# A change to a kernel

A Trainium2 kernel in raw Bass. Each change is traced through the code before it is run; then its result is given, and at the end why.

## The inputs

From the reference program:

~~~python
kernel_name = 'mk_macaron_d1_jaxref_r8_5e2197'
~~~

The reference program's inputs, by name, type and shape:

~~~text
L0_attn_x: float32 [2, 512, 256]
L0_attn_wq: float32 [2048, 256]
L0_attn_wk: float32 [512, 256]
L0_attn_wv: float32 [512, 256]
L0_attn_wo: float32 [256, 2048]
L0_ffn_gate_w: float32 [32, 256]
L0_ffn_Wg: float32 [32, 256, 96]
L0_ffn_Wu: float32 [32, 256, 96]
L0_ffn_Wd: float32 [32, 96, 256]
L0_ffn_cWg: float32 [16, 256, 128]
L0_ffn_cWu: float32 [16, 256, 128]
L0_ffn_cWd: float32 [16, 128, 256]
~~~

## The kernel

This version passes the check below. Parts that the changes do not touch are left out, as marked.

~~~python
import numpy as np
import concourse.bass as bass
from concourse import mybir
from contextlib import ExitStack
P = 128
B, S, D = 2, 512, 256
T = B * S
TT = T // P
SB = S // P
KD = D // P
H, HKV, DH = 16, 4, 128
GROUPS = H // HKV
E, TOP_K, MI = 32, 4, 96
NCH, CI = 16, 128
# ... lines 15 to 25 stand in the diff
DEPTH = 2
BEHIND = 7
# ... lines 28 to 34 stand in the diff
    ACT = mybir.ActivationFunctionType
    AX = mybir.AxisListType
    ctx = ExitStack()
    with ctx:
        def sb(name, shape, dt=f32):
            return ctx.enter_context(nc.sbuf_tensor(name, shape, dt))
        def sem(name):
            return ctx.enter_context(nc.semaphore(name))
        def sems(name, n):
            return [sem(f"{name}{i}") for i in range(n)]
        xn_dram = [nc.dram_tensor(f"xn_dram{l}", (T, D), f32).ap() for l in range(2)]
        z_dram = [nc.dram_tensor(f"z_dram{l}", (T * TOP_K + SLOT_TILES * P, D), f32).ap() for l in range(2)]
        w_ch_sb = sb("w_ch_sb", [P, NCH * CH_COLS])
        w_down_sb = sb("w_down_sb", [MI, E * D])
        gate_sb = sb("gate_sb", [P, KD, E])
        x_sb = sb("x_sb", [P, TT, D])
        xn_sb = sb("xn_sb", [P, TT, D])
# ... lines 52 to 67 stand in the diff
        rvar = sb("rvar", [P, TT])
        rstd = sb("rstd", [P, TT])
# ... lines 70 to 72 left out
        ixf = sb("ixf", [P, TT, TOP_K])
        member2 = sb("member2", [P, 2, TT, E], f16)
        member = sb("member", [P, TT, E], f16)
        top_rel = sb("top_rel", [P, TT, TOP_K])
# ... lines 77 to 87 stand in the diff
        slot_qi = sb("slot_qi", [P, TT * TOP_K], i32)
# ... lines 89 to 98 stand in the diff
        dest_empty = sb("dest_empty", [P, QW])
        dest = sb("dest", [P, QW], i32)
        rot = sb("rot", [P, 2, S])
        cos_sb, sin_sb = rot[:, 0, :], rot[:, 1, :]
        wkv_sb = sb("wkv_sb", [P, 2, KD, DH])
        wk_sb, wv_sb = wkv_sb[:, 0, :, :], wkv_sb[:, 1, :, :]
        wq_all = sb("wq_all", [P, 2, KD, DH])
        wq_sb = [wq_all[:, u, :, :] for u in range(2)]
        wo_all = sb("wo_all", [P, 2, D])
# ... lines 108 to 110 left out
        rope = sb("rope", [P, 4, S])
        rope_a, rope_b = [rope[:, u, :] for u in range(2)], [rope[:, 2 + u, :] for u in range(2)]
        kqT = sb("kqT", [P, 4, S])
# ... lines 114 to 125 left out
        with nc.sbuf_tensor("w_exp_sb", [P, E * EXP_COLS], f32) as w_exp_sb:
# ... lines 127 to 139 left out
        w_whole = {("q", u): wq_all[:, u, :, :].rearrange("p k n -> p (k n)") for u in range(2)}
        w_whole |= {("o", u): wo_sb[u] for u in range(2)}
# ... lines 142 to 150 stand in the diff
        act = [rot[:, 1, u * WI:(u + 1) * WI] for u in range(2)]
        actT = [wkv_sb[:, u, :, :] for u in range(2)]
        y_sb = [probs_all[:, u * D:(u + 1) * D] for u in range(YB)]
        z_rooms = [kqT[:, 0:2, :].rearrange("p a s -> p (a s)"), kqT[:, 2:4, :].rearrange("p a s -> p (a s)"),
# ... lines 155 to 160 stand in the diff
        dest_hot = kqT[:, 0, 0:TOP_K * QW].rearrange("p (k q) -> p k q", q=QW)
# ... lines 162 to 168 stand in the diff
        gate_in, const_in = sem("gate_in"), sem("const_in")
        x_loaded = sems("x_loaded", TT)
        w_in = sems("w_in", NCH)
        dve_step = sem("dve_step")
        rvar_ready, rstd_ready = sem("rvar_ready"), sem("rstd_ready")
        xn_ready, xnT_mm, xnT_copied = sem("xn_ready"), sem("xnT_mm"), sem("xnT_copied")
        xn_stored = sems("xn_stored", 2)
        logits_mm = sem("logits_mm")
        top_ready, index_ready, rel_ready, exp_ready = sem("top_ready"), sem("index_ready"), sem("rel_ready"), sem("exp_ready")
# ... lines 178 to 188 stand in the diff
        results_stored = sem("results_stored")
        xgT_ready = sems("xgT_ready", 2)
        h_mm, silu_ready, act_ready = sems("h_mm", 2), sems("silu_ready", 2), sems("act_ready", 2)
        actT_mm, actT_ready = sems("actT_mm", 2), sems("actT_ready", 2)
        y_mm, y_copied = sems("y_mm", 2), sem("y_copied")
        z_in, z_scaled, x_part = sems("z_in", ZB), sem("z_scaled"), sem("x_part")
        x_done = sem("x_done")
        out_stored = sem("out_stored")
        kv_in, wq_in, wo_in, decay_in = sem("kv_in"), sems("wq_in", 2), sems("wo_in", 2), sems("decay_in", 2)
        kv_copied = sem("kv_copied")
        idle_ready = sem("idle_ready")
        proj_mm, rope_read, roped = sem("proj_mm"), sem("rope_read"), sem("roped")
        scores_mm, masked = sem("scores_mm"), sems("masked", 2)
# ... lines 202 to 208 stand in the diff
        def uses(l, t, s, buffers):
            return (l * SLOT_TILES + t - s + buffers - 1) // buffers
        def skip(eng, l, t, rings):
            for ring in rings:
                for s, signal in enumerate(ring):
                    eng.wait_ge(signal, uses(l, t, s, len(ring)))
# ... lines 215 to 233 stand in the diff
            if n < 0:
                return [("q", 0, 0), ("k", 0, 0), ("v", 0, 0), ("v", 0, 1), ("k", 0, 1), ("t", 0, 0)]
# ... lines 236 to 262 left out
        def load_results(sp, l, between=None):
            sp.wait_ge(results_stored, l + 1)
            for i in range(TT):
                n = l * TT + i
                if between and i == ZB:
                    between()
                if n >= ZB:
# ... lines 270 to 275 stand in the diff
                sp.dma_start(x_sb[:, i, :], x_in[i * P:(i + 1) * P, :]).then_inc(x_loaded[i], 16)
                if i == 1:
                    sp.dma_start(ident_sb[:], ident[:, :]).then_inc(gate_in, 16)
                    sp.dma_start(gate_sb[:], gate[:, :, :]).then_inc(gate_in, 16)
# ... lines 280 to 304 stand in the diff
                sp.dma_start(wk_sb, wk[g, :, :]).then_inc(kv_in, 16)
                sp.dma_start(wv_sb, wv[g, :, :]).then_inc(kv_in, 16)
            def load_head(h):
                u = h % 2
                if h >= 2:
                    sp.wait_ge(proj_mm, order.index(("q", 2 * (h - 2) + 1, 1)) + 1)
                sp.dma_start(wq_sb[u], wq[h, :, :]).then_inc(wq_in[u], 16)
                if h >= 2:
                    sp.wait_ge(pv_mm, B * (h - 1))
                sp.dma_start(decay_sb[u], decay[h, :, :]).then_inc(decay_in[u], 16)
                if h >= 2:
                    sp.wait_ge(wo_mm, 2 * (h - 1))
                sp.dma_start(wo_sb[u], wo[h, :, :]).then_inc(wo_in[u], 16)
            def first_loads():
                load_kv(0)
                load_head(0)
                sp.dma_start(cos_sb, cos[:, :]).then_inc(const_in, 16)
                sp.dma_start(sin_sb, sin[:, :]).then_inc(const_in, 16)
            load_results(sp, 0, first_loads)
            for h in range(1, H):
                load_head(h)
                if h % GROUPS == 1 and h // GROUPS + 1 < HKV:
# ... lines 327 to 333 stand in the diff
                sp.dma_start(out[i * P:(i + 1) * P, :], x_sb[:, i, :]).then_inc(out_stored, 16)
            sp.wait_ge(out_stored, 16 * TT)
        def split_lo(pool, key):
            buffer = split_buffer(key)
            pool.wait_ge(w_split_hi, split_order.index(key) + 1)
            nc.gpsimd.tensor_tensor(w_lo[buffer], w_whole[buffer], w_hi[buffer].bitcast(f32),
                                    ALU.subtract).then_inc(w_split, 1)
        def one_hot_r(eng, n):
            return eng.tensor_scalar(hot_r[:, n, :], iota16_sb[:], slot_r[:, n:n + 1], None, ALU.is_equal)
        def moe_pool(pool, l):
# ... lines 344 to 347 left out
            pool.wait_ge(ids_ready, l + 1)
            def gather(t):
# ... lines 350 to 356 stand in the diff
                if t == 0:
# ... lines 358 to 378 stand in the diff
                if i < TT:
                    pool.wait_ge(z_scaled, n + 1)
                    nc.gpsimd.tensor_tensor(x_sb[:, i, :], x_sb[:, i, :], z_sb[n % ZB][:, TOP_K - 1, :], ALU.add).then_inc(x_part, 1)
# ... lines 382 to 384 left out
                if l == 0 and i >= lag:
                    pool.wait_ge(xnT_copied, TT + i - lag + 1)
                    cols = slice((i - lag) * P, (i - lag + 1) * P)
                    nc.gpsimd.tensor_tensor(xnT_lo[:, :, cols], xnT[:, :, cols], xnT_hi[:, :, cols].bitcast(f32),
                                            ALU.subtract).then_inc(xnT_split, 1)
        @block.gpsimd
        def _(pool):
# ... lines 392 to 458 left out
        def norm_act(act_e, s, beside=None):
            def transposed(i):
# ... lines 461 to 465 left out
                rows = xT_ps[n % 2][:, 0:D].rearrange("p (k t) -> p k t", k=KD)
# ... lines 467 to 490 left out
                transposed(i)
        def moe_act(act_e, l, beside=None):
# ... lines 493 to 499 stand in the diff
                act_e.wait_ge(act_ready[s], n)
                nc.scalar.activation(silu_g[s], h_ps[s][:, 0:WI], ACT.Silu).then_inc(silu_ready[s], 1)
            def results_out(t):
                s, n = slot_of(l, t)
                act_e.wait_ge(y_mm[s], n + 1)
                y, _ = slot_of(l, t, YB)
                if t >= YB:
                    act_e.wait_ge(y_scattered[l][t % YB], t // YB * 16)
                nc.scalar.activation(y_sb[y], y_ps[s][:, 0:D], ACT.Copy).then_inc(y_copied, 1)
            def tiles(a, b):
                for t in range(a, b):
# ... lines 511 to 522 stand in the diff
            norm_act(act_e, 1)
            copy_projected(act_e, ("v", 0, 0))
# ... lines 525 to 551 left out
        def norm_dve(dve, tick, s, beside=None):
            done = {}
            def after(key):
                if key in done:
                    dve.wait_ge(dve_step, done[key])
            def add(i, k):
# ... lines 558 to 606 left out
        def route_dve(dve, tick, link, l):
            if l == 0:
                dve.wait_ge(const_in, 16 * N_CONST)
            def members(a, b):
# ... lines 611 to 614 left out
                for h in range(2):
                    ins = nc.vector.tensor_tensor(member2[:, h, a:b, :], chosen[:, a:b, 2 * h, :], chosen[:, a:b, 2 * h + 1, :], ALU.add)
# ... lines 617 to 626 left out
            top_index(dve, l, TT - 1)
            members(TT - 2, TT).then_inc(member_ready, 1)
# ... lines 629 to 655 stand in the diff
            hot_q4 = hot_q.rearrange("p (t k) q -> p t k q", k=TOP_K)
            for k in range(TOP_K):
                equal = tick(nc.vector.tensor_tensor(hot_q4[:, :, k, :], iota16_sb[:, 0:QW].unsqueeze(1).broadcast_to([P, TT, QW]),
                                                     slot_q4[:, :, k].unsqueeze(2).broadcast_to([P, TT, QW]), ALU.is_equal))
                for n in pairs[k * TT:(k + 1) * TT]:
                    if n not in pool_hot:
                        one_hot_r(nc.vector, n).then_inc(hot_r_by_dve, 1)
# ... lines 663 to 677 stand in the diff
            link(nc.vector.tensor_reduce(dest_k[:], dest_hot.rearrange("p k q -> p q k"), AX.X, ALU.add))
            link(nc.vector.scalar_tensor_tensor(dest_k[:], ids_sum[:], float(TOP_K), dest_k[:], ALU.mult, ALU.add))
            nc.vector.scalar_tensor_tensor(dest[:], dest_k[:], -float(TOP_K), dest_empty[:], ALU.add, ALU.add).then_inc(dest_ready, 1)
# ... lines 681 to 690 left out
        def experts_dve(dve, l):
            def rows_in(t):
                g, gn = slot_of(l, t, XG)
                s, n = slot_of(l, t)
                dve.wait_ge(xg_used[g], gn + 1)
                dve.wait_ge(h_mm[s], n)
                nc.vector.tensor_copy(xgT[s], xT_ps[s][:, 0:D].rearrange("p (k t) -> p k t", k=KD)).then_inc(xgT_ready[s], 1)
            def hidden_in(t):
                s, n = slot_of(l, t)
                dve.wait_ge(actT_mm[s], n + 1)
                dve.wait_ge(y_mm[s], n)
                nc.vector.tensor_copy(actT[s][0:MI, 0, :], aT_ps[s][0:MI, 0:P])
                nc.vector.tensor_copy(actT[s][:, 1, :], aT_ps[s][:, P:2 * P]).then_inc(actT_ready[s], 1)
            def product(t):
                s, n = slot_of(l, t)
                dve.wait_ge(silu_ready[s], n + 1)
                dve.wait_ge(actT_mm[s], n)
                nc.vector.tensor_tensor(act[s][:, 0:MI], silu_g[s][:, 0:MI], h_ps[s][:, WI:WI + MI], ALU.mult)
                nc.vector.scalar_tensor_tensor(act[s][:, MI:WI], silu_g[s][:, MI:WI], SMALL_SCALE,
                                               h_ps[s][:, WI + MI:2 * WI], ALU.mult, ALU.mult).then_inc(act_ready[s], 1)
            def tiles(a, b):
                for t in range(a, b):
                    rows_in(t)
                    if t >= 2:
# ... lines 715 to 728 stand in the diff
                dve.wait_ge(x_part, n + 1)
            return nc.vector.scalar_tensor_tensor(x_sb[:, i, :], z_sb[n % ZB][:, k, :], wgt[:, i, k:k + 1], x_sb[:, i, :],
                                                  ALU.mult, ALU.add)
        def attention_dve(dve):
            dve.wait_ge(const_in, 16 * (N_CONST + 2))
            def rotate(p):
# ... lines 735 to 737 left out
                dve.wait_ge(proj_mm, order.index(p) + 1)
# ... lines 739 to 745 left out
            def mask(n, c):
# ... lines 747 to 751 left out
                for a, b in ((0, HALF), (HALF, PAIR)):
                    ins = nc.vector.tensor_tensor(probs[c][:, a:b], sc_ps[c][:, a:b], decay_sb[h % 2][:, 0:b - a], ALU.mult)
# ... lines 754 to 775 left out
        def _(dve):
# ... lines 777 to 781 left out
            def link(ins):
                dve.wait_ge(dve_step, tick(ins))
# ... lines 784 to 793 left out
            for i in range(0, TT, 2):
                last = {}
# ... lines 796 to 807 left out
        def transpose_rows(pe, s, after=None):
# ... lines 809 to 820 left out
        def moe_pe(pe, l):
            def logits(i):
# ... lines 823 to 825 left out
                for k in range(KD):
                    ins = nc.tensor.matmul(logit_ps[i][:, 0:E], xnT[:, k, i * P:(i + 1) * P], gate_sb[:, k, :],
                                           start=(k == 0), stop=(k == KD - 1))
                ins.then_inc(logits_mm, 1)
            transpose_rows(pe, 2 * l, logits)
# ... lines 831 to 838 stand in the diff
                n = i * TOP_K + k
                if i == 0:
                    pe.wait_ge(hot_q_ready, l * TOP_K + k + 1)
                for signal, made in ((hot_r_by_dve, dve_hot), (hot_r_by_pool, pool_hot)):
                    if n in made:
                        pe.wait_ge(signal, l * len(made) + made.index(n) + 1)
                ins = nc.tensor.matmul(ids_ps[:, k * QW:(k + 1) * QW], hot_r[:, n, :], hot_q[:, n, :],
                                       start=(i == 0), stop=(i == TT - 1))
# ... lines 847 to 856 stand in the diff
                s, n = slot_of(l, t)
                pe.wait_ge(xg_ready[l][t % XG], (t // XG + 1) * 16)
                pe.wait_ge(xgT_ready[s], n)
# ... lines 860 to 876 stand in the diff
                pe.wait_ge(act_ready[s], n + 1)
# ... lines 878 to 922 stand in the diff
                at = order.index(p)
                if at == 5:
                    pe.wait_ge(kv_copied, 2)
                elif at >= 5 and order[at - 1] in copied:
                    pe.wait_ge(kv_copied, copied.index(order[at - 1]) + 1)
                elif at >= 5:
                    pe.wait_ge(rope_read, rotated.index(order[at - 1]) + 1)
# ... lines 930 to 991 left out
            def output(n):
# ... lines 993 to 997 left out
                for t in range(SB):
                    cols = slice(t * P, (t + 1) * P)
                    for o, w in ((oT_hi, hi), (oT_lo, hi), (oT_hi, lo)):
                        ins = nc.tensor.matmul(res_ps[(n % B) * SB + t], o[n % 2][:, cols], w, start=False, stop=False,
                                               skip_group_check=True)
# ... lines 1003 to 1032 left out
        def _(pe):
# ... lines 1034 to 1039 left out
def _constants():
# ... lines 1041 to 1045 left out
    cos = np.concatenate([c, c], 0)
    sin = np.concatenate([s, -s], 0)
# ... lines 1048 to 1051 left out
    decay = np.concatenate([within, to_query], 2).astype(f)
    key = (np.arange(P)[:, None, None] + P * np.arange(2)[None, None, :]).astype(f)
    key_decay = np.exp(-lam[None, :, None] * (HALF - 1 - key)).astype(f).reshape(P, 2 * H)
    ident = np.eye(P, dtype=f)
# ... lines 1056 to 1066 stand in the diff
    from concourse import mybir as _mybir
    from concourse.bass_utils import run_bass_kernel_spmd as _run
    def contract_first(w, heads):
        w = np.asarray(w)
# ... lines 1071 to 1083 stand in the diff
    nc = _bacc.Bacc("TRN2", target_bir_lowering=False, num_devices=1)
    args = {}
    for name, a in arrays.items():
        arrays[name] = a = np.ascontiguousarray(a)
# ... lines 1088 to 1092 left out
~~~

## The check

Each version is built for the chip and then run in the instruction-level simulator with its race detector on. The run must end, and the outputs must be finite and agree with the reference within bounds. A version can fail by a data race, a semaphore race, a deadlock, NaN or inf, wrong values, a read of memory that it has not written, or a refusal by the build. The simulator fills memory that was never written with NaN and refuses most reads of bytes that still belong to an earlier tile. The race detector takes semaphore waits and drains, with what follows from them, as order. Queue order serves between TensorE's matmuls and transposes, except in the row-tile case below; on another engine it does not order a compute instruction's write after an earlier compute instruction's read, whatever the distance. It also counts as data races, when nothing orders them, two engines on one PSUM bank and 32-partition quadrant, reads included; two matmuls from different row tiles of one tiling mode into one bank and quadrant; and two Pool instructions in which different Q7 cores both read or both write the same 16 partitions, the cores being counted from each operand's start partition. A wait on an engine's compute instruction covers its earlier compute instructions. Most reads of SBUF or PSUM bytes last written under another tensor's name are refused, padding included.

## Change 1, to the kernel above

~~~diff
--- before.py
+++ after.py
@@ -15,11 +15,16 @@
 SMALL_SCALE = 0.05
 EPS = 1e-5
 PAIRS = TT * TOP_K
-SLOT_TILES = PAIRS + E - 1
-MIN_TILES = T * TOP_K // P
-GROUP = 2
-QW = SLOT_TILES + 1
-LOAD = 4
+GRAIN = P // 4
+GRAINS = (T * TOP_K - TOP_K * P) // GRAIN
+SLOT_TILES = E + GRAINS // 4
+MIN_TILES = E + 4
+GROUP = 4
+QW = 64
+STAGED = 12
+FIRST = (13, 18, 23, 28)
+SEQ = [q for e in range(E) for q in [e, *(E + i for i, after in enumerate(FIRST) if after == e)]] + list(range(E + len(FIRST), SLOT_TILES))
+QUAD_AT = [SEQ.index(E + q) for q in range(SLOT_TILES - E)]
 XG, YB, ZB = 4, 4, 6
 LAG = 8
 HALF = S // 2
@@ -28,7 +33,7 @@
 WI = MI + CI
 EXP_COLS = KD * 2 * MI
 CH_COLS = KD * 2 * CI + D
-def macaron_kernel(nc, x_in, gate, w_exp, w_ch, w_down, wq, wk, wv, wo, decay, key_decay, cos, sin, ident, tri, iotas, iota16, scan_keep, out):
+def macaron_kernel(nc, x_in, gate, w_exp, w_ch, w_down, wq, wk, wv, wo, decay, key_decay, cos, sin, ident, tri, iotas, iota16, out):
     f32, f16, i32, u32 = mybir.dt.float32, mybir.dt.float16, mybir.dt.int32, mybir.dt.uint32
     f32r = mybir.dt.float32r
     ALU = mybir.AluOpType
@@ -52,16 +57,14 @@
         xnT = sb("xnT", [P, KD, T])
         ident_sb = sb("ident_sb", [P, P])
         tri_sb = sb("tri_sb", [P, 2, P], f16)
-        iotas_sb = sb("iotas_sb", [P, E + TT + TT + TOP_K + 1 + QW])
+        iotas_sb = sb("iotas_sb", [P, E + TT + TOP_K + 1 + QW])
         iota_e = iotas_sb[:, 0:E]
-        thr_sb = iotas_sb[:, E:E + TT]
-        tok1 = iotas_sb[:, E + TT:E + 2 * TT]
-        iota_k = iotas_sb[:, E + 2 * TT:E + 2 * TT + TOP_K]
-        part = iotas_sb[:, E + 2 * TT + TOP_K:][:, 0:1]
-        dump = iotas_sb[:, E + 2 * TT + TOP_K + 1:]
+        tok1 = iotas_sb[:, E:E + TT]
+        iota_k = iotas_sb[:, E + TT:E + TT + TOP_K]
+        part = iotas_sb[:, E + TT + TOP_K:][:, 0:1]
+        dump = iotas_sb[:, E + TT + TOP_K + 1:]
         iota16_sb = sb("iota16_sb", [P, P], f16)
         idle_ones = sb("idle_ones", [P, P])
-        scan_keep_sb = sb("scan_keep_sb", [P, E * TT])
         stats = sb("stats", [P, 2, 6])
         mv = sb("mv", [P, TT, 2])
         var_eps = sb("var_eps", [P, TT])
@@ -77,11 +80,14 @@
         top_exp = sb("top_exp", [P, TT, TOP_K])
         top_sum = sb("top_sum", [P, TT])
         wgt = sb("wgt", [P, TT, TOP_K])
-        ntile = sb("ntile", [P, E])
-        ntile_incl = sb("ntile_incl", [P, E])
-        ntile_excl = sb("ntile_excl", [P, E])
+        beyond = sb("beyond", [P, E], i32)
+        grains_i = sb("grains_i", [P, E], i32)
+        grains = sb("grains", [P, E])
+        grains_incl = sb("grains_incl", [P, E])
+        grains_excl = sb("grains_excl", [P, E])
         ones_e = sb("ones_e", [P, E])
-        slot_base = sb("slot_base", [P, E, TT])
+        moved = sb("moved", [P, E])
+        slot_moved = sb("slot_moved", [P, TT, E])
         slot_te = sb("slot_te", [P, TT, E])
         slotf = sb("slotf", [P, TT * TOP_K])
         slot_ix = sb("slot_ix", [P, TT * TOP_K], i32)
@@ -89,10 +95,11 @@
         slot_ri = sb("slot_ri", [P, TT * TOP_K], i32)
         slot_q = sb("slot_q", [P, TT * TOP_K])
         slot_r = sb("slot_r", [P, TT * TOP_K])
-        n_used = sb("n_used", [1, 1], i32)
-        tile_ge = sb("tile_ge", [QW, E])
-        tile_e = sb("tile_e", [QW, 1])
-        tile_ec = sb("tile_ec", [1, 2, QW], i32)
+        grains_up = sb("grains_up", [1, 1], i32)
+        n_quads = sb("n_quads", [1, 1], i32)
+        grain_ge = sb("grain_ge", [GRAINS, E])
+        grain_e = sb("grain_e", [GRAINS, 1])
+        grain_ec = sb("grain_ec", [1, 2, GRAINS], i32)
         ids = sb("ids", [P, QW], i32)
         ids_sum = sb("ids_sum", [P, QW])
         dest_k = sb("dest_k", [P, QW])
@@ -142,9 +149,6 @@
         w_whole |= {("k", 0): wkv_sb[:, 0, :, :].rearrange("p k n -> p (k n)")}
         w_hi, w_lo = [{key: room[:, (a + 5 * b) * D:(a + 5 * b + 1) * D] for a, key in enumerate(w_whole)} for b in range(2)]
         chosen = probs_all[:, 0:TT * TOP_K * E].rearrange("p (t k e) -> p t k e", t=TT, k=TOP_K)
-        over = wo_all[:, 0, :].rearrange("p (e t) -> p e t", t=TT)
-        tot_incl, tot_excl = [wq_all[:, a, :, :].rearrange("p k n -> p (k n)").rearrange("p (e t) -> p e t", t=TT)
-                              for a in range(2)]
         xg = [decay_all[:, u // 2, (u % 2) * D:(u % 2 + 1) * D] for u in range(XG)]
         xgT = [oT_all[:, u * D:(u + 1) * D].rearrange("p (k t) -> p k t", k=KD) for u in range(2)]
         silu_g = [rot[:, 0, u * WI:(u + 1) * WI] for u in range(2)]
@@ -155,6 +159,10 @@
                    rope[:, 0:2, :].rearrange("p a s -> p (a s)"), rope[:, 2:4, :].rearrange("p a s -> p (a s)"),
                    oT_all[:, :], probs_all[:, 0:TOP_K * D]]
         z_sb = [room.rearrange("p (k d) -> p k d", d=D) for room in z_rooms]
+        kqT_flat, rope_flat, xnT_flat = [a[:, :, :].rearrange("p a s -> p (a s)") for a in (kqT, rope, xnT)]
+        exp_staged = [xnT_flat[:, j * EXP_COLS:(j + 1) * EXP_COLS] for j in range(4)]
+        ch_staged = [(kqT_flat, rope_flat)[j // 2][:, j % 2 * CH_COLS:(j % 2 + 1) * CH_COLS] for j in range(4)]
+        down_staged = [(kqT_flat, rope_flat)[j // 2][0:MI, 2 * CH_COLS + j % 2 * D:2 * CH_COLS + (j % 2 + 1) * D] for j in range(4)]
         hot_r = rope[:, :, :].rearrange("p a s -> p (a s)").bitcast(f16).rearrange("p (n r) -> p n r", r=P)
         hot_q = v_all[:, :].bitcast(f16).rearrange("p (n q) -> p n q", q=QW)
         slot_pick = oT_all[:, :].rearrange("p (t k e) -> p t k e", t=TT, k=TOP_K)
@@ -162,7 +170,7 @@
         bank = [ctx.enter_context(nc.psum_tensor(f"bank{i}", [P, 512], f32)) for i in range(8)]
         xT_ps = [bank[0], bank[1]]
         logit_ps = [bank[2 + i % 6] for i in range(TT)]
-        rank_ps, tot_ps, ids_ps, tile_ps = bank[3], bank[4], bank[5], bank[6]
+        rank_ps, ids_ps, grain_ps = bank[3], bank[5], bank[6]
         h_ps, aT_ps, y_ps = [bank[2], bank[3]], [bank[4], bank[5]], [bank[6], bank[7]]
         o_ps, sc_ps = bank[1], [bank[2], bank[3]]
         res_ps = [bank[4 + i // 2][:, (i % 2) * D:(i % 2 + 1) * D] for i in range(TT)]
@@ -178,11 +186,11 @@
         member_ready, rank_mm = sem("member_ready"), sem("rank_mm")
         used_ready = sem("used_ready")
         slot_r_ready, hot_r_by_pool, hot_q_ready = sem("slot_r_ready"), sem("hot_r_by_pool"), sem("hot_q_ready")
-        hot_r_by_dve, tile_e_ready, tile_e_mm = sem("hot_r_by_dve"), sem("tile_e_ready"), sem("tile_e_mm")
-        ids_mm, ids_ready, tiles_ready, dest_ready = sem("ids_mm"), sem("ids_ready"), sem("tiles_ready"), sem("dest_ready")
+        hot_r_by_dve, grain_e_ready, grain_e_mm = sem("hot_r_by_dve"), sem("grain_e_ready"), sem("grain_e_mm")
+        ids_mm, ids_ready, grains_ready, dest_ready = sem("ids_mm"), sem("ids_ready"), sem("grains_ready"), sem("dest_ready")
         w_split_hi, w_split, xnT_split, o_split = sem("w_split_hi"), sem("w_split"), sem("xnT_split"), sem("o_split")
         w_reloaded = sem("w_reloaded")
-        w_ready = sem("w_ready")
+        staged = sems("staged", 2)
         xg_used = sems("xg_used", XG)
         xg_ready = [sems(f"xg_ready{l}_", XG) for l in range(2)]
         y_scattered = [sems(f"y_scattered{l}_", YB) for l in range(2)]
@@ -202,7 +210,7 @@
         v_scaled, q_scaled = sem("v_scaled"), sem("q_scaled")
         pv_mm, o_copied, wo_mm = sem("pv_mm"), sem("o_copied"), sem("wo_mm")
         x2_copied = sem("x2_copied")
-        N_CONST = 5
+        N_CONST = 4
         def slot_of(l, t, buffers=2):
             n = l * SLOT_TILES + t
             return n % buffers, n // buffers
@@ -215,19 +223,20 @@
                     left = uses(l + 1, 0, s, len(ring)) - uses(l, t, s, len(ring))
                     if left:
                         eng.sem_inc(signal, left)
-        def tiles_used(eng, l):
+        def quads_used(eng, l):
             eng.wait_ge(used_ready, l + 1)
-            return eng.value_load(n_used[0:1, 0:1], min_val=MIN_TILES, max_val=SLOT_TILES)
-        def grouped(eng, used, tiles, drain, t=MIN_TILES):
+            return eng.value_load(n_quads[0:1, 0:1], min_val=0, max_val=SLOT_TILES - E)
+        def further_quads(eng, quads, alone, done, t=MIN_TILES):
             if t >= SLOT_TILES:
-                drain(SLOT_TILES)
+                done(SLOT_TILES)
                 return
             end = min(t + GROUP, SLOT_TILES)
-            with eng.If(used > t):
-                tiles(t, end)
-                grouped(eng, used, tiles, drain, end)
+            with eng.If(quads <= t - E):
+                done(t)
             with eng.Else():
-                drain(t)
+                for u in range(t, end):
+                    alone(u)
+                further_quads(eng, quads, alone, done, end)
         UNITS, GU = H * B, GROUPS * B
         def projections(n, place):
             g, m = n // GU, n % GU
@@ -270,6 +279,25 @@
                     sp.wait_ge(x_done, n - ZB + 1)
                 sp.dma_start(z_sb[n % ZB], z_dram[l][i * P * TOP_K:(i + 1) * P * TOP_K, :]
                              .rearrange("(p k) d -> p k d", k=TOP_K)).then_inc(z_in[n % ZB], 16)
+        def stage_quads(sp, l):
+            sp.wait_ge(grains_ready, l + 1)
+            sp.wait_ge(dest_ready, l + 1)
+            def stage(q):
+                if q >= 1:
+                    s, n = slot_of(l, QUAD_AT[q - 1])
+                    sp.wait_ge(y_mm[s], n + 1)
+                (_, es), (_, cs) = [nc.values_load_multi_w_load_instructions(
+                    grain_ec[0:1, i, 4 * q:4 * q + 4], engines=(mybir.EngineType.SP,), min_val=0, max_val=most,
+                    skip_runtime_bounds_check_because="clamped to E - 1") for i, most in ((0, E - 1), (1, NCH - 1))]
+                for j in range(4):
+                    sp.dma_start(exp_staged[j], w_exp[bass.ds(es[j], 1), :, :].rearrange("e p n -> p (e n)")).then_inc(staged[l], 16)
+                for j in range(4):
+                    sp.dma_start(ch_staged[j], w_ch[bass.ds(cs[j], 1), :, :].rearrange("c p n -> p (c n)")).then_inc(staged[l], 16)
+                for j in range(4):
+                    sp.dma_start(down_staged[j], w_down[bass.ds(es[j], 1), :, :].rearrange("e p n -> p (e n)")).then_inc(staged[l], 16)
+            for q in range(MIN_TILES - E):
+                stage(q)
+            further_quads(sp, quads_used(sp, l), lambda t: stage(SEQ[t] - E), lambda t: None)
         @block.sync
         def _(sp):
             for i in range(TT):
@@ -280,25 +308,17 @@
             sp.dma_start(tri_sb[:], tri[:, :, :]).then_inc(const_in, 16)
             sp.dma_start(iota16_sb[:], iota16[:, :]).then_inc(const_in, 16)
             sp.dma_start(iotas_sb[:], iotas[:, :]).then_inc(const_in, 16)
-            sp.dma_start(scan_keep_sb[:], scan_keep[:, :]).then_inc(const_in, 16)
             sp.dma_start(key_decay_sb[:], key_decay[:, :]).then_inc(const_in, 16)
             def load_chunk(c):
-                sp.dma_start(w_exp_sb[:, 2 * c * EXP_COLS:2 * (c + 1) * EXP_COLS], w_exp[c, :, :]).then_inc(w_in[c], 16)
+                sp.dma_start(w_exp_sb[:, 2 * c * EXP_COLS:2 * (c + 1) * EXP_COLS].rearrange("p (e n) -> p e n", e=2), w_exp[2 * c:2 * c + 2, :, :].rearrange("e p n -> p e n")).then_inc(w_in[c], 16)
                 sp.dma_start(w_ch_sb[:, c * CH_COLS:(c + 1) * CH_COLS], w_ch[c, :, :]).then_inc(w_in[c], 16)
-                sp.dma_start(w_down_sb[:, c * 2 * D:(c + 1) * 2 * D], w_down[c, :, :]).then_inc(w_in[c], 16)
-            def count_chunk(c):
-                sp.wait_ge(w_in[c], 48)
-                sp.sem_inc(w_ready, 1)
-            for c in range(NCH - BEHIND):
+                sp.dma_start(w_down_sb[:, c * 2 * D:(c + 1) * 2 * D].rearrange("p (e n) -> p e n", e=2), w_down[2 * c:2 * c + 2, :, :].rearrange("e p n -> p e n")).then_inc(w_in[c], 16)
+            for c in range(NCH):
+                if c >= NCH - BEHIND:
+                    sp.wait_ge(xg_ready[0][max(0, c - (NCH - XG))], 16)
+                    sp.wait_ge(w_in[c - DEPTH], 48)
                 load_chunk(c)
-            for c in range(NCH - BEHIND - DEPTH):
-                count_chunk(c)
-            for c in range(NCH - BEHIND, NCH):
-                sp.wait_ge(xg_ready[0][max(0, c - (NCH - XG))], 16)
-                count_chunk(c - DEPTH)
-                load_chunk(c)
-            for c in range(NCH - DEPTH, NCH):
-                count_chunk(c)
+            stage_quads(sp, 0)
             def load_kv(g):
                 if g >= 1:
                     sp.wait_ge(proj_mm, max(order.index((kind, g - 1, 1)) for kind in "kv") + 1)
@@ -327,7 +347,9 @@
                     load_kv(h // GROUPS + 1)
             sp.wait_ge(wo_mm, UNITS)
             for c in range(NCH):
-                sp.dma_start(w_exp_sb[:, 2 * c * EXP_COLS:2 * (c + 1) * EXP_COLS], w_exp[c, :, :]).then_inc(w_reloaded, 16)
+                sp.dma_start(w_exp_sb[:, 2 * c * EXP_COLS:2 * (c + 1) * EXP_COLS].rearrange("p (e n) -> p e n", e=2),
+                             w_exp[2 * c:2 * c + 2, :, :].rearrange("e p n -> p e n")).then_inc(w_reloaded, 16)
+            stage_quads(sp, 1)
             load_results(sp, 1)
             for i in range(TT):
                 sp.wait_ge(x_done, TT + i + 1)
@@ -350,7 +372,7 @@
                 s, n = slot_of(l, t, XG)
                 pool.wait_ge(xg_used[s], n)
                 pool.indirect_dma_start(out=xg[s], out_offset=None, in_=xn_dram[l][:, :],
-                                        in_offset=bass.IndirectOffsetOnAxis(ap=ids[:, t:t + 1], axis=0)
+                                        in_offset=bass.IndirectOffsetOnAxis(ap=ids[:, SEQ[t]:SEQ[t] + 1], axis=0)
                                         ).then_inc(xg_ready[l][t % XG], 16)
             def scatter(t):
                 s, n = slot_of(l, t, YB)
@@ -358,21 +380,25 @@
                     pool.wait_ge(dest_ready, l + 1)
                 pool.wait_ge(y_copied, l * SLOT_TILES + t + 1)
                 pool.indirect_dma_start(out=z_dram[l][:, :],
-                                        out_offset=bass.IndirectOffsetOnAxis(ap=dest[:, t:t + 1], axis=0),
+                                        out_offset=bass.IndirectOffsetOnAxis(ap=dest[:, SEQ[t]:SEQ[t] + 1], axis=0),
                                         in_=y_sb[s], in_offset=None).then_inc(y_scattered[l][t % YB], 16)
             def tiles(a, b):
                 for t in range(a, b):
                     gather(t)
                     if t >= LAG:
                         scatter(t - LAG)
-            def drain(t):
-                for u in range(t - LAG, t):
-                    scatter(u)
+            def alone(t):
+                gather(t)
+                scatter(t)
+            def done(t):
                 for u in range(YB):
                     pool.wait_ge(y_scattered[l][u], 16 * uses(0, t, u, YB))
                 pool.sem_inc(results_stored, 1)
             tiles(0, MIN_TILES)
-            grouped(pool, tiles_used(pool, l), tiles, drain)
+            quads = quads_used(pool, l)
+            for t in range(MIN_TILES - LAG, MIN_TILES):
+                scatter(t)
+            further_quads(pool, quads, alone, done)
             lag = 0 if l else 5
             for i in range(TT + lag):
                 n = l * TT + i
@@ -493,7 +519,6 @@
             norm_act(act_e, 2 * l, beside)
             act_e.wait_ge(rel_ready, l + 1)
             nc.scalar.activation(top_exp[:], top_rel[:], ACT.Exp).then_inc(exp_ready, 1)
-            used = tiles_used(act_e, l)
             def silu(t):
                 s, n = slot_of(l, t)
                 act_e.wait_ge(h_mm[s], n + 1)
@@ -511,12 +536,16 @@
                     silu(t)
                     if t >= 2:
                         results_out(t - 2)
-            def drain(t):
-                results_out(t - 2)
-                results_out(t - 1)
+            def alone(t):
+                silu(t)
+                results_out(t)
+            def done(t):
                 skip(act_e, l, t, [silu_ready, [y_copied]])
             tiles(0, MIN_TILES)
-            grouped(act_e, used, tiles, drain)
+            quads = quads_used(act_e, l)
+            results_out(MIN_TILES - 2)
+            results_out(MIN_TILES - 1)
+            further_quads(act_e, quads, alone, done)
         @block.scalar
         def _(act_e):
             moe_act(act_e, 0)
@@ -629,27 +658,25 @@
             nc.vector.tensor_tensor(top_rel[:], top[:, :, 0:TOP_K], top[:, :, 0:1].broadcast_to([P, TT, TOP_K]),
                                     ALU.subtract).then_inc(rel_ready, 1)
             dve.wait_ge(rank_mm, l + 1)
-            tot = tot_ps[:, 0:TT * E].rearrange("p (e t) -> p e t", t=TT)
-            link(nc.vector.tensor_tensor_scan(tot_incl.rearrange("p e t -> p (e t)"), scan_keep_sb[:],
-                                              tot_ps[:, 0:TT * E], 0.0, ALU.mult, ALU.add))
-            nc.vector.tensor_tensor(tot_excl, tot_incl, tot, ALU.subtract)
-            link(nc.vector.tensor_tensor(over, tot_incl[:, :, TT - 1:TT].broadcast_to([P, E, TT]),
-                                         thr_sb.unsqueeze(1).broadcast_to([P, E, TT]), ALU.is_gt))
-            link(nc.vector.tensor_reduce(ntile[:], over, AX.X, ALU.add))
-            link(nc.vector.tensor_tensor_scan(ntile_incl[:], ones_e[:], ntile[:], 0.0, ALU.mult, ALU.add))
-            nc.vector.tensor_copy(n_used[:], ntile_incl[0:1, E - 1:E]).then_inc(used_ready, 1)
-            link(nc.vector.tensor_tensor(ntile_excl[:], ntile_incl[:], ntile[:], ALU.subtract))
-            link(nc.vector.scalar_tensor_tensor(slot_base[:], ntile_excl[:].unsqueeze(2).broadcast_to([P, E, TT]), float(P),
-                                                tot_excl, ALU.mult, ALU.add))
-            link(nc.vector.tensor_tensor(slot_te[:], rank_ps[:, 0:TT * E].rearrange("p (t e) -> p t e", t=TT),
-                                         slot_base[:].rearrange("p e t -> p t e"), ALU.add))
+            rank = rank_ps[:, 0:TT * E].rearrange("p (t e) -> p t e", t=TT)
+            link(nc.vector.tensor_scalar(beyond[:], rank_ps[:, TT * E:(TT + 1) * E], float(GRAIN - 1 - P), 0.0, ALU.add, ALU.max))
+            link(nc.vector.tensor_single_scalar(grains_i[:], beyond[:], 5, ALU.arith_shift_right))
+            link(nc.vector.tensor_copy(grains[:], grains_i[:]))
+            link(nc.vector.tensor_tensor_scan(grains_incl[:], ones_e[:], grains[:], 0.0, ALU.mult, ALU.add))
+            nc.vector.tensor_scalar(grains_up[:], grains_incl[0:1, E - 1:E], 3.0, None, ALU.add)
+            link(nc.vector.tensor_tensor(grains_excl[:], grains_incl[:], grains[:], ALU.subtract))
+            nc.vector.tensor_single_scalar(n_quads[:], grains_up[:], 2, ALU.arith_shift_right).then_inc(used_ready, 1)
+            link(nc.vector.tensor_scalar(moved[:], grains_excl[:], float(GRAIN), float((E - 1) * P), ALU.mult, ALU.add))
+            link(nc.vector.scalar_tensor_tensor(slot_moved[:], rank, float(P), moved[:].unsqueeze(1).broadcast_to([P, TT, E]),
+                                                ALU.is_ge, ALU.mult))
+            link(nc.vector.tensor_tensor(slot_te[:], rank, slot_moved[:], ALU.add))
             link(nc.vector.tensor_tensor(slot_pick, chosen, slot_te[:].unsqueeze(2).broadcast_to([P, TT, TOP_K, E]),
                                          ALU.mult))
             link(nc.vector.tensor_reduce(slotf[:], slot_pick.rearrange("p t k e -> p (t k) e"), AX.X, ALU.add))
             link(nc.vector.tensor_copy(slot_ix[:], slotf[:]))
             nc.vector.tensor_single_scalar(slot_qi[:], slot_ix[:], 7, ALU.arith_shift_right)
             link(nc.vector.tensor_single_scalar(slot_ri[:], slot_ix[:], P - 1, ALU.bitwise_and))
-            nc.vector.tensor_copy(slot_q[:], slot_qi[:])
+            nc.vector.tensor_tensor(slot_q[:], ixf[:].rearrange("p t k -> p (t k)"), slot_qi[:], ALU.max)
             nc.vector.tensor_copy(slot_r[:], slot_ri[:]).then_inc(slot_r_ready, 1)
             dve.wait_ge(slot_r_ready, l + 1)
             slot_q4 = slot_q[:].rearrange("p (t k) -> p t k", k=TOP_K)
@@ -663,15 +690,15 @@
                 dve.wait_ge(dve_step, equal)
                 nc.vector.tensor_tensor(hot_q4[:, :, k, :], hot_q4[:, :, k, :], tok1.unsqueeze(2).broadcast_to([P, TT, QW]),
                                         ALU.mult).then_inc(hot_q_ready, 1)
-            link(nc.vector.tensor_scalar(tile_ge[:], ntile_incl[0:QW, :], part[0:QW, :], None, ALU.is_le))
-            nc.vector.tensor_reduce(tile_e[:], tile_ge[:], AX.X, ALU.add).then_inc(tile_e_ready, 1)
+            link(nc.vector.tensor_scalar(grain_ge[:], grains_incl[0:GRAINS, :], part[0:GRAINS, :], None, ALU.is_le))
+            nc.vector.tensor_reduce(grain_e[:], grain_ge[:], AX.X, ALU.add).then_inc(grain_e_ready, 1)
             ids4 = ids_ps[:, 0:TOP_K * QW].rearrange("p (k q) -> p k q", q=QW)
             dve.wait_ge(ids_mm, l + 1)
             link(nc.vector.tensor_reduce(ids_sum[:], ids4.rearrange("p k q -> p q k"), AX.X, ALU.add))
             nc.vector.tensor_scalar(ids[:], ids_sum[:], -1.0, 0.0, ALU.add, ALU.max).then_inc(ids_ready, 1)
-            dve.wait_ge(tile_e_mm, l + 1)
-            link(nc.vector.tensor_scalar(tile_ec[:, 0, :], tile_ps[0:1, 0:QW], float(E - 1), None, ALU.min))
-            nc.vector.tensor_single_scalar(tile_ec[:, 1, :], tile_ec[:, 0, :], 1, ALU.arith_shift_right).then_inc(tiles_ready, 1)
+            dve.wait_ge(grain_e_mm, l + 1)
+            link(nc.vector.tensor_scalar(grain_ec[:, 0, :], grain_ps[0:1, 0:GRAINS], float(E - 1), None, ALU.min))
+            nc.vector.tensor_single_scalar(grain_ec[:, 1, :], grain_ec[:, 0, :], 1, ALU.arith_shift_right).then_inc(grains_ready, 1)
             link(nc.vector.scalar_tensor_tensor(dest_hot, ids4, 0.0, iota_k.unsqueeze(2).broadcast_to([P, TOP_K, QW]),
                                                 ALU.is_gt, ALU.mult))
             nc.vector.scalar_tensor_tensor(dest_empty[:], ids_sum[:], 0.0, dump, ALU.is_equal, ALU.mult)
@@ -715,14 +742,18 @@
                         hidden_in(t - 2)
                     if t >= 1:
                         product(t - 1)
-            def drain(t):
-                hidden_in(t - 2)
-                product(t - 1)
-                hidden_in(t - 1)
+            def alone(t):
+                rows_in(t)
+                product(t)
+                hidden_in(t)
+            def done(t):
                 skip(dve, l, t, [xgT_ready, actT_ready, act_ready])
-            used = tiles_used(dve, l)
             tiles(0, MIN_TILES)
-            grouped(dve, used, tiles, drain)
+            quads = quads_used(dve, l)
+            hidden_in(MIN_TILES - 2)
+            product(MIN_TILES - 1)
+            hidden_in(MIN_TILES - 1)
+            further_quads(dve, quads, alone, done)
         def combine(dve, l, i, k):
             n = l * TT + i
             if k == 0:
@@ -831,8 +862,12 @@
             pe.wait_ge(member_ready, l + 1)
             pe.wait_ge(const_in, 16 * N_CONST)
             mem = member[:].rearrange("p t e -> p (t e)")
-            nc.tensor.matmul(rank_ps[:, 0:TT * E], tri_sb[:, 0, :], mem, start=True, stop=True)
-            nc.tensor.matmul(tot_ps[:, 0:TT * E], tri_sb[:, 1, :], member[:].rearrange("p t e -> p e t"), start=True, stop=True).then_inc(rank_mm, 1)
+            nc.tensor.matmul(rank_ps[:, 0:TT * E], tri_sb[:, 0, :], mem, start=True, stop=False, skip_group_check=True)
+            for i in range(TT):
+                later = rank_ps[:, (i + 1) * E:(TT + 1) * E].rearrange("p (t e) -> p t e", e=E)
+                ins = nc.tensor.matmul(later, tri_sb[:, 1, :], member[:, i:i + 1, :].broadcast_to([P, TT - i, E]),
+                                       start=False, stop=(i == TT - 1), skip_group_check=True)
+            ins.then_inc(rank_mm, 1)
             keep_busy(12)
             dve_hot = [n for n in pairs if n not in pool_hot]
             for k, i in [(k, i) for k in range(TOP_K) for i in range(TT)]:
@@ -847,10 +882,10 @@
                 if i % 2 == 0:
                     keep_busy(1)
             ins.then_inc(ids_mm, 1)
-            pe.wait_ge(tile_e_ready, l + 1)
-            nc.tensor.transpose(tile_ps[0:1, 0:QW], tile_e[:, 0:1], ident_sb[0:QW, 0:QW]).then_inc(tile_e_mm, 1)
+            pe.wait_ge(grain_e_ready, l + 1)
+            nc.tensor.transpose(grain_ps[0:1, 0:GRAINS], grain_e[:, 0:1], ident_sb[0:GRAINS, 0:GRAINS]).then_inc(grain_e_mm, 1)
             keep_busy(20)
-            pe.wait_ge(tiles_ready, l + 1)
+            pe.wait_ge(grains_ready, l + 1)
             pe.wait_ge(ids_ready, l + 1)
             def rows_T(t):
                 g, gn = slot_of(l, t, XG)
@@ -860,17 +895,29 @@
                 for k in range(KD):
                     ins = nc.tensor.transpose(xT_ps[s][:, k * P:(k + 1) * P], xg[g][:, k * P:(k + 1) * P], ident_sb[:])
                 ins.then_inc(xg_used[g], 1)
-            def up(t, e, c):
+            def row_groups(t):
+                if SEQ[t] < E:
+                    e, c = SEQ[t], SEQ[t] // 2
+                    return [(slice(0, P), w_exp_sb[:, e * EXP_COLS:(e + 1) * EXP_COLS], w_ch_sb[:, c * CH_COLS:(c + 1) * CH_COLS],
+                             w_down_sb[:, e * D:(e + 1) * D])]
+                return [(slice(j * GRAIN, (j + 1) * GRAIN), exp_staged[j], ch_staged[j], down_staged[j]) for j in range(4)]
+            def up(t):
                 s, n = slot_of(l, t)
                 pe.wait_ge(xgT_ready[s], n + 1)
                 pe.wait_ge(act_ready[s], n)
+                if SEQ[t] >= E:
+                    pe.wait_ge(staged[l], 16 * STAGED * (SEQ[t] - E + 1))
                 h2 = h_ps[s][:, 0:2 * WI].rearrange("p (a n) -> p a n", a=2)
                 for k in range(KD):
-                    w = w_exp_sb[:, bass.ds(e * EXP_COLS + k * 2 * MI, 2 * MI)]
-                    nc.tensor.matmul(h2[:, :, 0:MI], xgT[s][:, k, :], w.rearrange("p (a n) -> p a n", a=2), start=(k == 0), stop=(k == KD - 1))
+                    for rows, w_e, w_c, w_d in row_groups(t):
+                        nc.tensor.matmul(h2[rows, :, 0:MI], xgT[s][:, k, rows],
+                                         w_e[:, k * 2 * MI:(k + 1) * 2 * MI].rearrange("p (a n) -> p a n", a=2),
+                                         start=(k == 0), stop=(k == KD - 1))
                 for k in range(KD):
-                    w = w_ch_sb[:, bass.ds(c * CH_COLS + k * 2 * CI, 2 * CI)]
-                    ins = nc.tensor.matmul(h2[:, :, MI:WI], xgT[s][:, k, :], w.rearrange("p (a n) -> p a n", a=2), start=(k == 0), stop=(k == KD - 1))
+                    for rows, w_e, w_c, w_d in row_groups(t):
+                        ins = nc.tensor.matmul(h2[rows, :, MI:WI], xgT[s][:, k, rows],
+                                               w_c[:, k * 2 * CI:(k + 1) * 2 * CI].rearrange("p (a n) -> p a n", a=2),
+                                               start=(k == 0), stop=(k == KD - 1))
                 ins.then_inc(h_mm[s], 1)
             def act_T(t):
                 s, n = slot_of(l, t)
@@ -878,45 +925,43 @@
                 pe.wait_ge(actT_ready[s], n)
                 nc.tensor.transpose(aT_ps[s][0:MI, 0:P], act[s][:, 0:MI], ident_sb[:])
                 nc.tensor.transpose(aT_ps[s][:, P:2 * P], act[s][:, MI:WI], ident_sb[:]).then_inc(actT_mm[s], 1)
-            def down(t, e, c):
+            def down(t):
                 s, n = slot_of(l, t)
                 pe.wait_ge(actT_ready[s], n + 1)
                 if l * SLOT_TILES + t >= 2:
                     pe.wait_ge(y_copied, l * SLOT_TILES + t - 1)
-                nc.tensor.matmul(y_ps[s][:, 0:D], actT[s][0:MI, 0, :], w_down_sb[:, bass.ds(e * D, D)], start=True, stop=False)
-                nc.tensor.matmul(y_ps[s][:, 0:D], actT[s][:, 1, :],
-                                 w_ch_sb[:, bass.ds(c * CH_COLS + KD * 2 * CI, D)],
-                                 start=False, stop=True).then_inc(y_mm[s], 1)
-            held = {}
+                for rows, w_e, w_c, w_d in row_groups(t):
+                    nc.tensor.matmul(y_ps[s][rows, 0:D], actT[s][0:MI, 0, rows], w_d[0:MI, :], start=True, stop=False)
+                for rows, w_e, w_c, w_d in row_groups(t):
+                    ins = nc.tensor.matmul(y_ps[s][rows, 0:D], actT[s][:, 1, rows], w_c[:, KD * 2 * CI:], start=False, stop=True)
+                ins.then_inc(y_mm[s], 1)
             def tiles(a, b):
                 for t in range(a, b):
                     rows_T(t)
                     if t >= 2:
                         act_T(t - 2)
                     if t >= 3:
-                        down(t - 3, *held[t - 3])
-                    if t % LOAD == 0:
-                        (_, es), (_, cs) = [nc.values_load_multi_w_load_instructions(
-                            tile_ec[0:1, i, t:t + LOAD], engines=(mybir.EngineType.PE,), min_val=0, max_val=most,
-                            skip_runtime_bounds_check_because="clamped to E - 1") for i, most in ((0, E - 1), (1, NCH - 1))]
-                        for j in range(LOAD):
-                            held[t + j] = es[j], cs[j]
-                        if l == 1 and t == 0:
-                            pe.wait_ge(w_reloaded, 16 * NCH)
-                        if l == 0:
-                            last = pe.value_load(tile_ec[0:1, 1, t + LOAD - 1:t + LOAD], min_val=0, max_val=NCH - 1)
-                            pe.wait_ge(w_ready, last + 1)
-                    up(t, *held[t])
-            def drain(t):
-                act_T(t - 2)
-                down(t - 3, *held[t - 3])
-                act_T(t - 1)
-                down(t - 2, *held[t - 2])
-                down(t - 1, *held[t - 1])
+                        down(t - 3)
+                    if l == 0 and SEQ[t] < E and SEQ[t] % 2 == 0:
+                        pe.wait_ge(w_in[SEQ[t] // 2], 48)
+                    if l == 1 and t == 0:
+                        pe.wait_ge(w_reloaded, 16 * NCH)
+                    up(t)
+            def alone(t):
+                rows_T(t)
+                up(t)
+                act_T(t)
+                down(t)
+            def done(t):
                 skip(pe, l, t, [xg_used, h_mm, actT_mm, y_mm])
-            used = tiles_used(pe, l)
             tiles(0, MIN_TILES)
-            grouped(pe, used, tiles, drain)
+            quads = quads_used(pe, l)
+            act_T(MIN_TILES - 2)
+            down(MIN_TILES - 3)
+            act_T(MIN_TILES - 1)
+            down(MIN_TILES - 2)
+            down(MIN_TILES - 1)
+            further_quads(pe, quads, alone, done)
         def attention_pe(pe):
             def project(p):
                 kind, n, b = p
@@ -1056,11 +1101,10 @@
     tri = np.stack([np.triu(np.ones((P, P)), 1), np.ones((P, P))], 1).astype(np.float16)
     p = np.arange(P)[:, None]
     row = lambda a: np.tile(a, (P, 1))
-    iotas = np.concatenate([row(np.arange(E)), row(P * np.arange(TT)), p + P * np.arange(TT)[None, :] + 1, row(np.arange(TOP_K)),
+    iotas = np.concatenate([row(np.arange(E)), p + P * np.arange(TT)[None, :] + 1, row(np.arange(TOP_K)),
                             p, TOP_K * T + p + P * np.arange(QW)[None, :] + TOP_K], 1).astype(f)
     iota16 = row(np.arange(P)).astype(np.float16)
-    keep = np.tile(np.tile(np.r_[0.0, np.ones(TT - 1)], E), (P, 1)).astype(f)
-    return dict(decay=decay, key_decay=key_decay, cos=cos, sin=sin, ident=ident, tri=tri, iotas=iotas, iota16=iota16, scan_keep=keep)
+    return dict(decay=decay, key_decay=key_decay, cos=cos, sin=sin, ident=ident, tri=tri, iotas=iotas, iota16=iota16)
 def kernel(L0_attn_x, L0_attn_wq, L0_attn_wk, L0_attn_wv, L0_attn_wo, L0_ffn_gate_w, L0_ffn_Wg, L0_ffn_Wu, L0_ffn_Wd,
            L0_ffn_cWg, L0_ffn_cWu, L0_ffn_cWd):
     import concourse.bacc as _bacc
@@ -1071,13 +1115,13 @@
         return w.reshape(heads, -1, KD, P).transpose(0, 3, 2, 1).reshape(heads, P, -1)
     wg, wu, wd = np.asarray(L0_ffn_Wg), np.asarray(L0_ffn_Wu), np.asarray(L0_ffn_Wd)
     cg, cu, cd = np.asarray(L0_ffn_cWg), np.asarray(L0_ffn_cWu), np.asarray(L0_ffn_cWd)
-    up = np.stack([wg, wu], 2).reshape(NCH, 2, KD, P, 2 * MI).transpose(0, 3, 1, 2, 4).reshape(NCH, P, -1)
+    up = np.stack([wg, wu], 2).reshape(E, KD, P, 2 * MI).transpose(0, 2, 1, 3).reshape(E, P, -1)
     cup = np.stack([cg, cu], 2).reshape(NCH, KD, P, 2 * CI).transpose(0, 2, 1, 3).reshape(NCH, P, -1)
     arrays = dict(
         x_in=np.asarray(L0_attn_x).reshape(T, D),
         gate=np.asarray(L0_ffn_gate_w).reshape(E, KD, P).transpose(2, 1, 0),
         w_exp=up, w_ch=np.concatenate([cup, cd], 2),
-        w_down=wd.reshape(NCH, 2, MI, D).transpose(0, 2, 1, 3).reshape(NCH, MI, 2 * D),
+        w_down=wd,
         wq=contract_first(L0_attn_wq, H), wk=contract_first(L0_attn_wk, HKV), wv=contract_first(L0_attn_wv, HKV),
         wo=np.asarray(L0_attn_wo).reshape(D, H, DH).transpose(1, 2, 0),
         **_constants())
~~~

### Trace

1. Hunks in order.
 - Constants: `GRAIN`=32, `GRAINS`=(4096-512)/32=112, `SLOT_TILES`=32+28=60, `MIN_TILES`=36, `GROUP`=4, `QW`=64, plus `SEQ` and `QUAD_AT`.
 - `scan_keep` is gone, and `iotas_sb` loses `thr_sb`.
 - `ntile*`, `slot_base` and `tile_*` become `grains*`, `moved`, `slot_moved` and `grain_*`. `over` and `tot_*` are removed.
 - New views: `exp_staged` in xnT, and `ch_staged` and `down_staged` in kqT and rope.
 - PSUM: `tot_ps` is gone and `grain_ps` is bank 6.
 - Semaphores: `w_ready` is gone, `staged[2]` is added, and `N_CONST` is 4.
 - `grouped` becomes `further_quads`. SP gains `stage_quads` and its chunk loads are reshaped. All engines get `alone` and `done`.
 - DVE has new routing arithmetic. PE has a chained rank and four row groups per quad. The host arrays are reshaped.

2. Sizes. `QW` was SLOT_TILES+1 = 63+1 = 64, so it keeps its value, as do `hot_q`, `ids_ps` (256 columns) and `dest_hot`. `iotas_sb` is 32+8+4+1+64 = 109 columns, and the host concatenates 32+8+4+1+64. SBUF loses `scan_keep_sb` (1024 B) and gains about 1 KiB spread over small tensors, while `slot_moved` replaces `slot_base`. No growth results.

3. Constants count. The remaining `const_in` DMAs are tri, iota16, iotas and key_decay: 4, equal to `N_CONST`. The attention wait of N_CONST+2 covers cos and sin.

4. Rank on PE. The first matmul has `start=True` on bank 3 columns 0:256, M=128. The Trainium skill's PSUM page says first_mm clears bits over the whole 2 KiB bank for the written quadrants, so columns 256:288 hold clear bits. For i=0, `later` is 32:288: columns 32:256 add, and 256:288 overwrite. For i=3 it is 128:288, with 5 blocks against a broadcast of TT-3=5. For i=7 it is 256:288, one block. Block j then holds the exclusive prefix within its tile plus all earlier tiles, and block 8 holds totals. The correctness of `stop=False, skip_group_check=True` follows.

5. Grain arithmetic. `beyond` = max(total-97, 0). Total 128 gives 31>>5 = 0, 129 gives 32>>5 = 1, and 160 gives 63>>5 = 1. `moved` = 32·excl+31·128. A rank of at least 128 gives slot 32·128+(rank-128)+32·excl. `slot_q` is max(expert, slot>>7): a rank below 128 gives slot>>7 = 0, hence the expert, and a moved slot gives at least 32. Values up to 63 are exact in f16.

6. Can grains exceed 112? Four experts of 1024 give 4·28 = 112. Five overflowing experts give at most (4096-640)/32+5·31/32 = 112.8, so 112. More experts give less. The quad count is at most 28, and `value_load` has max 28.

7. DVE hazards. `grains_up` is written without a link, then `link(grains_excl)` follows, whose wait covers the earlier instruction; `n_quads` then reads it. `slot_q` reads `ixf` and is waited on through `slot_r_ready`. `grain_ge` reads the linked `grains_incl`. `n_quads` is read late by five engines in layer 0. The layer-1 write comes after x_done, which depends on results from Pool, on SP's z loads (issued after SP's read) and on PE and ACT work after their reads.

8. Tile order. Quads stand at t=14, 20, 26, 32, then 36 to 59. `SEQ` has 36+24 = 60 entries. `ids[:, SEQ[t]]` and `dest[:, SEQ[t]]` use the same column. The largest dump row is 4096+59·128+127 = 11775, and `z_dram` has 4096+7680 = 11776 rows. In bounds.

9. Staging space. exp: 4·384 = 1536 of 2048 columns of xnT. ch and down: 2·320+2·256 = 1152 of 2048 in kqT and in rope. Does anyone still use those bytes? `dest_hot` (kqT) is finished before `dest_ready`. `hot_r` (rope) is read by PE before `ids_mm`, which DVE waits on before `dest_ready`. The logits' xnT reads precede the top-k. SP waits `grains_ready` and `dest_ready`, closing all three. The z loads into kqT and rope come after `results_stored`, which follows y_copied and hence y_mm.

10. Staging semaphore. q=0 makes 12 DMAs, 192, and PE at t=14 waits 16·12·1 = 192. stage(1) waits `y_mm[0] >= 8` (t=14: s=0, n=7), which follows PE's own wait for 192, so two batches are never in flight together. At t=20 PE waits 384. stage(4) waits for y_mm of t=32 (n=16, value 17), and t=36 waits 960. In layer 1 n grows by 30 per ring, matching the skipped increments. The wait on `y_mm` also covers the earlier up matmuls, so the overwrite is ordered after every read of quad q-1.

11. Deadlock at t=20? down(14) runs inside PE's t=17 trip and needs only `y_copied` at 13 and `actT_ready`. stage(1) then proceeds. At the tail, `alone` runs down(36) before up(37), so stage(5) can start. Pool's gather(36) then scatter(36) are matched by PE, DVE and ACT each handling tile 36 whole.

12. Drain after 36. PE has done down up to 32 and act_T up to 33, then act_T(34), down(33), act_T(35), down(34), down(35). DVE has done hidden_in up to 33 and product up to 34; the remaining three calls match. ACT does results 34 and 35. Pool has scattered up to 27 and then does 28 to 35, while ACT's result 33 waits for scatter 29; Pool's gather(35) needs only rows_T(31), so Pool reaches it.

13. Chunk loads. PE waits `w_in[SEQ[t]//2] >= 48` at each even expert, and the odd expert follows in PE order even where a quad lies between. SP's last waits need only gathers 0 to 3. All 16 chunks are waited on before the attention phase reuses the bytes. Host w_exp is (32,128,384) and wd is (32,96,256), matching the "e p n" views; k·192 columns match the old layout.

14. Column groups. `h2[rows]` with M=32 starts at partitions 0/32/64/96. The Trainium skill's TensorE page allows output start partitions 32j as column tiles, and its PSUM page calls groups in different quadrants of one bank independent. All have K from partition 0, so no two row tiles collide. `down` opens four groups, one per quadrant, then closes each; K=96 starts at partition 0. The second start for channel columns comes after the expert sums are complete. Grain 4q+j sits at rows 32j, with expert es[j] and channel e>>1: consistent.

15. Builder questions: merging `(e n)` with e of size 1, an empty If body on SP, and nested Else with SP registers. The printed lines show no violation; the internals are not visible.

16. Weighing: no fault found on the printed lines. The riskiest new access is SP's overwrite of the staged weights, closed by `sp.wait_ge(y_mm[s], n + 1)`. A refusal over group checks or rearranging is the leftover risk. The forecast is a pass.

Verdict before the run: it passes the check (chance of passing: 77 in 100).

### Result

The version passed the check.

## Why change 1 passed

A near version failed with a data race:

~~~text
RaceCondition: Single-core race (core 0)
WRITE(kqT) without proper synchronization with prior op READ(kqT) which is DVE instruction #121, but this WRITE is only synchronized with DVE instructions through #118. The current op is SDMA packets on HWDGE queue of SP (qSPDynamicHW) engines 0,1,2,3,4,5,6,7,8,9,10,11,12,13,14,15 (#66 on engine 0).
Prior Instruction I-8333 : DVE TensorReduce out=[dt.float32@dest_k_set:[[64, 128], [1, 64]]] in=[dt.float32@kqT_set:[[2048, 128], [1, 64], [64, 4]]] op=AluOpType.add axis=AxisListType.X  update:S[dve_step]++1
[cut]
~~~

From that version to this one (the hunks that bear on the fault; 6 others are left out):

~~~diff
--- before.py
+++ after.py
@@ -281,5 +282,5 @@
         def stage_quads(sp, l):
             sp.wait_ge(grains_ready, l + 1)
-            sp.wait_ge(ids_ready, l + 1)
+            sp.wait_ge(dest_ready, l + 1)
             def stage(q):
                 if q >= 1:
~~~

The easiest place to break is the new use of `kqT`. `ch_staged` and `down_staged` for j = 0 and 1 are views of `kqT_flat`, and `dest_hot` also lies in `kqT`. In `route_dve`, `dest_hot` is still reduced into `dest_k` after `ids_ready` and `grains_ready` have been incremented.

The passing version has SP run `sp.wait_ge(dest_ready, l + 1)` before the first staged DMA. `dest_ready` is incremented by the write of `dest`, after the linked reduce of `dest_hot`. A wait on an engine's compute instruction covers its earlier compute instructions, so that read is ordered before the overwrite.

The near version waited on `ids_ready` there. Its message names exactly this pair: an SDMA write of `kqT` on the SP queue against DVE's TensorReduce, instruction #121, from `kqT` into `dest_k`, with the write synchronized only through #118. The differing line that matters is that wait; the 6 other differing hunks are not printed.

Later batches are held by `sp.wait_ge(y_mm[s], n + 1)`, which follows PE's last matmul on the previous quad's staged weights. The rule that waits give the order comes from the check. The Trainium skill's DMA page likewise has the issuing engine wait on a semaphore before dispatch, since DMA engines do not wait themselves.

On a chip. No chip run of this version is shown, and a pass in the simulator leaves that open.

The trace in hindsight. The forecast was right. Step 9 decided it, naming `dest_hot`, `grains_ready` and `dest_ready`; step 10 closed the later batches.

- Step 9 is false in "2·320+2·256 = 1152". `CI` is 128, so `CH_COLS` is 2·2·128+256 = 768, and each room takes 2·768+2·256 = 2048 of 2048 columns: exactly full, still in bounds.
- Step 2's "gains about 1 KiB" recounts to 772 B before padding: 384 for three [P, E] tensors, 384 for `grain_ec`, 4 for the extra scalar.
- Step 13's "need only gathers 0 to 3" omits `sp.wait_ge(w_in[c - DEPTH], 48)`, which SP's own loads satisfy.

The pass settles step 15's builder doubts and step 4's group-check flags. Step 7's layer-1 ordering rests partly on left-out lines.

To carry over. When a change makes a DMA stage data into a buffer that also serves as scratch, find the last reader of every alias and check that the issuing engine waits, directly or through other engines' waits, on a semaphore incremented by that read or, if that read is a compute instruction, by a later compute instruction or drain of its engine. Recount the views' widths from the constants, since here they fill the room exactly.
